# A change to a kernel

A Trainium2 kernel in raw Bass. Each change is traced through the code before it is run; then its result is given, and at the end why.

## The inputs

The reference program's inputs, by name, type and shape:

~~~text
x: float32 [4, 256, 128]
ctx_512: float32 [4, 1601, 64]
L0_attn_Wq: float32 [128, 256]
L0_attn_Wk: float32 [128, 256]
L0_attn_Wv: float32 [128, 256]
L0_attn_Wo: float32 [256, 128]
L0_xattn_Wk: float32 [128, 128]
L0_xattn_bk: float32 [128]
L0_xattn_Wq: float32 [128, 128]
L0_xattn_bq: float32 [128]
L0_xattn_Wv: float32 [128, 128]
L0_xattn_bv: float32 [128]
L0_xattn_Wck: float32 [64, 128]
L0_xattn_bck: float32 [128]
L0_xattn_Wcq: float32 [128, 128]
L0_xattn_bcq: float32 [128]
L0_xattn_Wcv: float32 [64, 128]
L0_xattn_bcv: float32 [128]
L0_xattn_Wp: float32 [128, 128]
L0_xattn_bp: float32 [128]
L0_ffn_gate_W: float32 [8, 128]
L0_ffn_W_gate: float32 [8, 512, 128]
L0_ffn_W_up: float32 [8, 512, 128]
L0_ffn_W_down: float32 [8, 128, 512]
L1_attn_w_qkv: float32 [3072, 128]
L1_attn_w_fproj: float32 [64, 32]
L1_attn_b_fproj: float32 [64]
L1_attn_w_out: float32 [128, 1024]
L1_attn_b_out: float32 [128]
L1_xattn_ln1_g: float32 [128]
L1_xattn_ln1_b: float32 [128]
L1_xattn_ln2_g: float32 [128]
L1_xattn_ln2_b: float32 [128]
L1_xattn_a1_wq: float32 [16, 128, 32]
L1_xattn_a1_wk: float32 [16, 128, 32]
L1_xattn_a1_wv: float32 [16, 128, 32]
L1_xattn_a1_li1_w: float32 [512, 128]
L1_xattn_a1_li1_b: float32 [128]
L1_xattn_a1_lnx_g: float32 [128]
L1_xattn_a1_lnx_b: float32 [128]
L1_xattn_a1_lny_g: float32 [128]
L1_xattn_a1_lny_b: float32 [128]
L1_xattn_a1_ln3_g: float32 [128]
L1_xattn_a1_ln3_b: float32 [128]
L1_xattn_a1_li2_w: float32 [128, 512]
L1_xattn_a1_li2_b: float32 [512]
L1_xattn_a1_li3_w: float32 [512, 128]
L1_xattn_a1_li3_b: float32 [128]
L1_xattn_a2_wq: float32 [16, 128, 32]
L1_xattn_a2_wk: float32 [16, 64, 32]
L1_xattn_a2_wv: float32 [16, 64, 32]
L1_xattn_a2_li1_w: float32 [512, 128]
L1_xattn_a2_li1_b: float32 [128]
L1_xattn_a2_lnx_g: float32 [128]
L1_xattn_a2_lnx_b: float32 [128]
L1_xattn_a2_lny_g: float32 [64]
L1_xattn_a2_lny_b: float32 [64]
L1_xattn_a2_ln3_g: float32 [128]
L1_xattn_a2_ln3_b: float32 [128]
L1_xattn_a2_li2_w: float32 [128, 512]
L1_xattn_a2_li2_b: float32 [512]
L1_xattn_a2_li3_w: float32 [512, 128]
L1_xattn_a2_li3_b: float32 [128]
L1_ffn_centroids: float32 [8, 128]
L1_ffn_ln_g: float32 [8, 128]
L1_ffn_ln_b: float32 [8, 128]
L1_ffn_w1: float32 [8, 512, 128]
L1_ffn_b1: float32 [8, 512]
L1_ffn_w2: float32 [8, 128, 512]
L1_ffn_b2: float32 [8, 128]
~~~

## The kernel

This version passes the check below. Parts that the changes do not touch are left out, as marked.

~~~python
import itertools
from contextlib import ExitStack
import numpy as np
import concourse.bass as bass
from concourse import mybir
F32 = mybir.dt.float32
BF16 = mybir.dt.bfloat16
ALU = mybir.AluOpType
ACT = mybir.ActivationFunctionType
AX = mybir.AxisListType
P = 128
B = 4
N = 256
C = 128
CC = 64
T_CTX = 1601
KT_CTX = -(-T_CTX // P)
TAIL = T_CTX - (KT_CTX - 1) * P
NT = B * N // P
H = 16
BH = B * H
E = 8
F = 512
FB = F // P
# ... lines 25 to 28 left out
EXP_LN = "natural_log_exp_and_others"
# ... lines 30 to 37 left out
    def at(self, n):
        return n + self.base
    def passed(self, n):
        self.base += n
class K:
    def __init__(self):
        self.sems = {}
def columns(widths):
    at, n = {}, 0
    for name, w in widths:
        at[name] = (n, w)
# ... lines 49 to 53 left out
W1, W1_N = columns([("q", 1024), ("qr", 1024), ("k", 1024), ("kr", 1024), ("v", 1024), ("o", 1024),
                    ("cos", N), ("sin", N)])
WF, WF_N = columns([("fp", 128), ("fourier", N)])
# ... lines 57 to 74 left out
def stage_setup(nc, k, ctx, d):
    def sb(name, shape, dt=F32):
        return ctx.enter_context(nc.sbuf_tensor(name, shape, dt))
    k.ps = ctx.enter_context(nc.psum_tensor("ps", [P, 8, 512], F32))
    k.x = sb("x", [P, NT, C])
    k.xT = sb("xT", [P, NT * P])
    k.ident = sb("ident", [P, P])
    k.identb = sb("identb", [P, P], BF16)
# ... lines 83 to 85 left out
    k.ones = sb("ones", [P, P])
# ... lines 87 to 99 left out
        k.sems[name] = Sem(ctx, nc, name)
    sems = k.sems
    with nc.Block() as block:
        @block.sync
        def _(sp):
            for s in sems.values():
                sp.sem_inc(s.s, CREDIT)
            sp.dma_start(k.col[:, :], d["col"]).then_inc(sems["loaded"].s, 16)
            sp.dma_start(k.row[:, :], d["row"].broadcast_to([P, ROW_N])).then_inc(sems["loaded"].s, 16)
            sp.dma_start(k.x[:, :, :], d["x"].rearrange("(t p) c -> p t c", p=P)).then_inc(sems["loaded"].s, 16)
    with nc.Block() as block:
        @block.sync
        def _(sp):
            sp.wait_ge(sems["loaded"].s, sems["loaded"].at(48))
# ... lines 114 to 140 left out
def stage_norm(nc, k, src, dst, gain=None, shift=None):
    vec, act = k.sems["vec"], k.sems["act"]
# ... lines 143 to 168 left out
        def _(a):
            a.preload_act_table_set(EXP_LN)
            a.wait_ge(vec.s, vec.at(2))
            a.activation(k.ln_lg[:, :], k.ln_mv[:, :, 1], ACT.Ln, bias=k.eps[:, 0:1]).then_inc(act.s, 1)
            a.wait_ge(act.s, act.at(1))
            a.activation(k.ln_rs[:, :], k.ln_lg[:, :], ACT.Exp, scale=-0.5).then_inc(act.s, 1)
# ... lines 175 to 177 left out
    mm, read = k.sems["mm"], k.sems["read"]
    with nc.Block() as block:
        @block.tensor
        def _(pe):
            for t in range(NT):
                ins = pe.transpose(k.ps[:, t // 4, (t % 4) * P:(t % 4 + 1) * P], src[:, t, :], k.ident[:, :])
                if t % 4 == 3:
                    ins.then_inc(mm.s, 1)
# ... lines 186 to 201 left out
        def _(sp):
            for dst, src in moves:
                sp.dma_start(dst, src).then_inc(loaded.s, 16)
            sp.wait_ge(loaded.s, loaded.at(16 * len(moves)))
    loaded.passed(16 * len(moves))
class Scratch:
    def __init__(self, nc, name, D, T, which, exact=False, thin=False):
        self.D, self.T = D, T
# ... lines 210 to 214 left out
        shape = (3, BH * D, T) if thin else (self.passes, BH * D, self.spp, T)
# ... lines 216 to 232 left out
    def store(self, sp, sem, row0, tile, col0, width):
        if self.thin:
            sp.dma_start(self.ap[:, bass.ds(row0, P), col0:col0 + width].rearrange("a r t -> r a t"),
                         tile[:, :, :]).then_inc(sem.s, 16)
            return
        for ps, slot, n, part, rep in self.moves:
            i = tile[:, part:part + 1, :].broadcast_to([P, n, width]) if rep else tile[:, part:part + n, :]
            sp.dma_start(self.ap[ps, bass.ds(row0, P), slot:slot + n, col0:col0 + width], i).then_inc(sem.s, 16)
    def load_pairs(self, sp, sem, dst, s, G, low):
        R = self.R
        v = self.ap[0].rearrange("r s t -> (r s) t")[bass.ds(s * (G * R), G * R), :].rearrange(
            "(g two r) t -> two r g t", two=2, g=G // 2)
        for half in range(2):
# ... lines 246 to 248 left out
    def load(self, sp, sem, dst, s, G):
        D, R = self.D, self.R
# ... lines 251 to 257 left out
        for ps in range(self.passes):
# ... lines 259 to 262 left out
        self.D, self.T = D, T
# ... lines 264 to 267 left out
    def store(self, sp, sem, b, t0, n, tile):
        sp.dma_start(self.ap[bass.ds(b * self.NB, self.NB), t0:t0 + n, :].rearrange("k t c -> t k c"),
                     tile[0:n, :].rearrange("p (k c) -> p k c", c=P)).then_inc(sem.s, 16)
RING = 4
LAG = 2
def stage_project(nc, k, name, heads, values):
    mm, read, act, vec, pool = (k.sems[n] for n in ("mm", "read", "act", "vec", "pool"))
    wrote = [k.sems["wrote%d" % n] for n in range(RING)]
    vwrote = [k.sems["vwrote%d" % n] for n in range(RING)]
    units = [(item, c) for item in heads for c in range(2)]
    U = len(units)
    NV = NT if values else 0
    stored = [0] * RING
    before = []
# ... lines 282 to 284 left out
    if values:
        vsrc, vw, vbias, vals = values
        D, DP = vals.D, vals.DP
    with ExitStack() as ctx:
        full = ctx.enter_context(nc.sbuf_tensor(name + "_full", [P, RING, 512], F32))
# ... lines 290 to 296 left out
                    def _(v):
                        v.memset(vt[:, :, :], 1.0)
# ... lines 299 to 346 left out
            def _(g):
                for u in range(U):
                    g.wait_ge(vec.s, vec.at(firsts(u)))
                    g.tensor_tensor(rest[:, u % RING, :], full[:, u % RING, :], part[:, u % RING, 0, :],
                                    ALU.subtract).then_inc(pool.s, 1)
# ... lines 352 to 376 left out
def stage_attention(nc, k, name, T, scale, mask, qs, ks, vals, out):
# ... lines 378 to 383 left out
    NSH = 1 if fp32 else 2
# ... lines 385 to 388 left out
    NS = BH // G
# ... lines 390 to 407 left out
    PIECES = 2 if NSL == 2 else 4
    (scores, scores_read, negmax, shift_t, shift_in, st_ready, exp_done, probs_used, out_read,
     masked, vec, filled, divided, inverted) = (k.sems[n] for n in (
         "scores", "scores_read", "negmax", "shift_t", "shift_in", "st_ready", "exp_done", "probs_used",
         "out_read", "masked", "vec", "filled", "divided", "inverted"))
# ... lines 413 to 420 left out
    with ExitStack() as ctx:
        def sb(n, shape, dtype=F32):
            return ctx.enter_context(nc.sbuf_tensor(name + "_" + n, shape, dtype))
# ... lines 424 to 429 left out
        prob = sb("prob", [P, 2, 1024])
        pm = sb("pm", [P, 2, 2, G, P]) if mask == "after" else None
        mxp = sb("mxp", [P, 2 * G, 4]) if cross else None
        mx = sb("mx", [P, 2, 2 * G])
        negm = sb("negm", [P, 2, 2 * G, NSH], dt)
        sums = sb("sums", [P, 2, 2 * N])
# ... lines 436 to 449 left out
        with nc.Block() as block:
# ... lines 451 to 483 left out
            def _(pe):
                def score_slot(s, buf, j):
# ... lines 486 to 491 left out
                    qt, g0, ng, c = slots[j]
# ... lines 493 to 509 left out
                def shift_rows(s, buf):
# ... lines 511 to 542 left out
                def weigh(s, buf, grp, between=()):
# ... lines 544 to 551 left out
                    for kt in groups[grp]:
                        rows = tile_rows(kt)
                        last = kt == KT - 1
                        for ones in (False,) if folded else (False, True):
                            for g in range(G):
# ... lines 557 to 560 left out
                                if ones or mask != "after":
                                    ins = pe.matmul(o[:, q0:N], w, pr, start=(kt == 0 and not ones), stop=last,
                                                    skip_group_check=True)
# ... lines 564 to 566 left out
                                if kt == 1:
                                    ins = pe.matmul(o[:, 0:P], w, pr[:, 0:P], start=False, stop=last,
                                                    skip_group_check=True)
# ... lines 570 to 615 left out
            def _(v):
                def maxima(s, buf, between=None):
                    v.wait_ge(negmax.s, (s - 1) + negmax.base)
                    held = 0
                    for j, slot in enumerate(slots):
# ... lines 621 to 627 left out
                        qt, g0, ng, c = slot
# ... lines 629 to 638 left out
                    high = negm[:, buf % 2, :, 0]
# ... lines 640 to 652 left out
                def invert(s, buf, piece):
                    if piece == 0 and not folded:
                        v.wait_ge(out_read.s, (s + 1) + out_read.base)
                    w_ = N // PIECES
# ... lines 657 to 660 left out
                def both(s, buf, more=True):
# ... lines 662 to 683 left out
            def _(a):
                def shift(s, buf):
# ... lines 686 to 692 left out
                def step(s, buf, more=True):
                    for grp in range(NG):
# ... lines 695 to 698 left out
                        a.wait_ge(probs_used.s, (s * NG + (grp - 1)) + probs_used.base)
                        banks = k.ps[:, 2 + 2 * ring:4 + 2 * ring, :].rearrange("p a b -> p (a b)")
                        a.activation(prob[0:rows, ring, 0:n], banks[0:rows, 0:n], ACT.Exp,
                                     scale=scale).then_inc(exp_done.s, 1)
                        if grp == min(1, NG - 1) and more:
                            shift(s + 1, (buf + 1) % NBUF)
                    a.wait_ge(divided.s, (s - 1) + divided.base)
                    a.wait_ge(probs_used.s, (s + 1) * NG + probs_used.base)
                    n = N if folded else 2 * N
                    a.activation(sums[:, buf % 2, 0:n], k.ps[:, 6, 0:n], ACT.Copy).then_inc(out_read.s, 1)
# ... lines 709 to 713 left out
            def _(g_):
                if folded:
                    g_.memset(sums[:, :, 0:N], 0.0).then_inc(filled.s, 1)
                    g_.wait_ge(filled.s, filled.at(1))
                if RS > R:
                    for r in (32, 64):
                        g_.memset(qb[r:r + 32, :, :, :, :], 0.0).then_inc(filled.s, 1)
                if paired:
                    for r in (SR, 64 + SR):
                        g_.memset(qz[r:r + NSH, :, :, :], 0.0).then_inc(filled.s, 1)
                    g_.memset(ones_of_k(64 + SR), ONES).then_inc(filled.s, 1)
                if RS == R and not paired:
                    g_.memset(kb[SR:SR + NSH, :, 0, :, :] if fp32 else ones_of_k(SR), 1.0 if fp32 else ONES).then_inc(
                        filled.s, 1)
                g_.wait_ge(filled.s, filled.at(NF))
                def masks(s, buf):
                    keep = k.keep_kq[:, :].unsqueeze(1).broadcast_to([P, G, P])
                    for kt in range(2):
                        ring = (buf * NG + kt) % 2
                        g_.wait_ge(exp_done.s, (s * NG + (kt + 1)) + exp_done.base)
                        g_.wait_ge(probs_used.s, (s * NG + (kt - 1)) + probs_used.base)
                        i = prob[:, ring, :].rearrange("p (g n) -> p g n", g=G)
                        g_.tensor_tensor(pm[:, ring, kt, :, :], i[:, :, kt * P:(kt + 1) * P], keep,
                                         ALU.mult).then_inc(masked.s, 1)
                def divide(s, buf):
                    g_.wait_ge(inverted.s, (s + 1) + inverted.base)
                    g_.tensor_tensor(out[:, bass.ds(s * N, N)], sums[:, buf % 2, 0:N], sums[:, buf % 2, N:2 * N],
                                     ALU.mult).then_inc(divided.s, 1)
                def both(s, buf, more=True):
# ... lines 743 to 750 left out
    for s_, n_ in [(scores, NS * NSL + 3 * folded), (scores_read, NS * NSL + 3 * folded), (negmax, NS),
                   (shift_t, NS), (shift_in, NS), (st_ready, NS * NG), (exp_done, NS * NG),
                   (probs_used, NS * NG), (out_read, NS), (divided, NS), (inverted, NS),
                   (masked, NS * NG if mask == "after" else 0), (vec, VI * NS), (filled, NF), (vfilled, NVF)] \
            + [(o, NS // NBUF * 16 * NDMA) for o in ops] + [(o, NS // 2 * 16 * NVD) for o in arrived]:
        s_.passed(n_)
def stage_output(nc, k, terms, w, bias):
    mm2, vec = k.sems["mm2"], k.sems["vec"]
    nb = w.shape[1] // C
    with nc.Block() as block:
        @block.gpsimd
        def _(g):
            if bias is not None:
                g.tensor_tensor(k.x[:, :, :], k.x[:, :, :], bias.unsqueeze(1).broadcast_to([P, NT, C]),
                                ALU.add).then_inc(k.sems["pool"].s, 1)
        @block.tensor
        def _(pe):
            for t in range(NT):
                todo = [(o, j) for o in terms for j in range(nb)]
                for n, (o, j) in enumerate(todo):
                    c0 = ((t // 2) * nb + j) * N + (t % 2) * P
                    ins = pe.matmul(k.ps[:, t // 4, (t % 4) * P:(t % 4 + 1) * P], o[:, c0:c0 + P],
                                    w[:, j * C:(j + 1) * C], start=(n == 0), stop=(n == len(todo) - 1))
                if t % 4 == 3:
                    ins.then_inc(mm2.s, 1)
        @block.vector
        def _(v):
            if bias is not None:
                v.wait_ge(k.sems["pool"].s, k.sems["pool"].at(1))
            for half in range(2):
                v.wait_ge(mm2.s, mm2.at(half + 1))
                xs = k.x[:, half * 4:half * 4 + 4, :].rearrange("p t c -> p (t c)")
                v.tensor_tensor(xs, k.ps[:, half, :], xs, ALU.add).then_inc(vec.s, 1)
    mm2.passed(2)
# ... lines 785 to 802 stand in the diff
                pe.matmul(k.ps[:, 7, 0:N], sub(wf, WF, "fp", 32), sub(wf, WF, "fourier", 32),
                          start=True, stop=True).then_inc(mm.s, 1)
            @block.scalar
            def _(a):
                a.wait_ge(mm.s, mm.at(1))
                a.activation(fenc[:, :], k.ps[:, 7, 0:N], ACT.Identity,
# ... lines 809 to 879 stand in the diff
        self.max_at, self.made_at = {}, {}
        self.reads = []
        self.groups = groups
        for s in range(-2, groups):
            for p in range(STEPS):
                late = []
                if 0 <= s + 2 < groups and p < 4:
                    late.append(("key", s + 2, p))
                if 0 <= s + 1 < groups and 2 <= p < 6:
                    late.append(("value", s + 1, p - 2))
                if 0 <= s + 1 < groups and p == STEPS - 1:
                    late.append(("shift", s + 1, 0))
                m = [("max", s + 1, n) for n in range(*MAX_AT[p])] if 0 <= s + 1 < groups else []
                early, m = m[0:3], m[3:]
# ... lines 894 to 902 left out
        self.index = {slot: n for n, slot in enumerate(self.reads)}
# ... lines 904 to 911 left out
def stage_context_rows(nc, k, name, ctx_rows, gain, shift, cT):
    mm, read, act, vec, loaded = (k.sems[n] for n in ("mm", "read", "act", "vec", "loaded"))
    W = KT_CTX * P
    order = (0, 2, 1, 3)
    with ExitStack() as ctx:
        def sb(n, shape, dtype=F32):
            return ctx.enter_context(nc.sbuf_tensor(name + "_" + n, shape, dtype))
        rows = sb("rows", [P, B, KT_CTX, CC])
        square = sb("square", [P, 2, KT_CTX, CC])
        both = sb("both", [P, 2, KT_CTX, 2 * CC])
# ... lines 922 to 924 left out
            def _(g):
                g.memset(rows[:, :, KT_CTX - 1, :], 0.0)
        with nc.Block() as block:
            @block.sync
            def _(sp):
                for n, b in enumerate(order):
                    src = ctx_rows[b * T_CTX:(b + 1) * T_CTX, :]
                    sp.dma_start(rows[:, b, 0:KT_CTX - 1, :], src[0:T_CTX - TAIL, :].rearrange(
                        "(t p) c -> p t c", p=P)).then_inc(loaded.s, 16)
                    sp.dma_start(rows[0:TAIL, b, KT_CTX - 1, :], src[T_CTX - TAIL:T_CTX, :]).then_inc(loaded.s, 16)
                    sp.wait_ge(loaded.s, loaded.at(32 * (n + 1)))
            @block.vector
            def _(v):
                def over(a, b):
                    return a[:, b, :].unsqueeze(2).broadcast_to([P, KT_CTX, CC])
                for n, b in enumerate(order):
                    v.wait_ge(loaded.s, loaded.at(32 * (n + 1)))
                    v.tensor_reduce(total[:, b, :], rows[:, b, :, :], AX.X, ALU.add).then_inc(vec.s, 1)
                    v.wait_ge(vec.s, vec.at(6 * n + 1))
                    v.tensor_scalar(mean[:, b, :], total[:, b, :], 1.0 / CC, None, ALU.mult).then_inc(vec.s, 1)
                    v.wait_ge(vec.s, vec.at(6 * n + 2))
                    v.tensor_tensor(rows[:, b, :, :], rows[:, b, :, :], over(mean, b), ALU.subtract).then_inc(vec.s, 1)
                    v.wait_ge(act.s, act.at(3 * n + 1))
                    v.tensor_reduce(total[:, b, :], square[:, n % 2, :, :], AX.X, ALU.add).then_inc(vec.s, 1)
                    v.wait_ge(vec.s, vec.at(6 * n + 4))
                    v.tensor_scalar(var[:, b, :], total[:, b, :], 1.0 / CC, None, ALU.mult).then_inc(vec.s, 1)
                    v.wait_ge(act.s, act.at(3 * n + 3))
                    half = b // 2
                    v.tensor_tensor(both[:, b % 2, :, half * CC:(half + 1) * CC], rows[:, b, :, :], over(rs, b),
                                    ALU.mult).then_inc(vec.s, 1)
                for i in range(2):
                    for q in range(4):
                        w = 512 if q < 3 else P
                        v.wait_ge(mm.s, mm.at(4 * i + q + 1))
                        v.tensor_scalar(cT[:, i * W + q * 512:i * W + q * 512 + w], k.ps[:, 4 * i + q, 0:w], gain, shift,
                                        ALU.mult, ALU.add).then_inc(read.s, 1)
# ... lines 961 to 984 left out
def stage_queries(nc, k, srcT, w, full, high, low):
    mm, act, vec = (k.sems[n] for n in ("mm", "act", "vec"))
    units = [(j, c) for j in range(4) for c in range(2)]
    with nc.Block() as block:
        @block.tensor
        def _(pe):
            for u, (j, c) in enumerate(units):
                pe.matmul(k.ps[:, u, :], w[:, j * P:(j + 1) * P], srcT[:, c * 512:(c + 1) * 512],
                          start=True, stop=True).then_inc(mm.s, 1)
        @block.scalar
        def _(a):
            for u, (j, c) in enumerate(units):
                a.wait_ge(mm.s, mm.at(u + 1))
                a.activation(full[:, j, c * 512:(c + 1) * 512], k.ps[:, u, :], ACT.Copy).then_inc(act.s, 1)
        @block.vector
        def _(v):
            for u, (j, c) in enumerate(units):
                cols = slice(c * 512, (c + 1) * 512)
                v.wait_ge(act.s, act.at(u + 1))
                v.tensor_copy(high[:, j, cols], full[:, j, cols]).then_inc(vec.s, 1)
                v.wait_ge(vec.s, vec.at(2 * u + 1))
                v.tensor_tensor(low[:, j, cols], full[:, j, cols], high[:, j, cols], ALU.subtract).then_inc(vec.s, 1)
# ... lines 1007 to 1009 left out
def stage_cross(nc, k, name, scale, cT, wk, wv, q, qh, ql, out):
    NS = B * 4
    G = 4
# ... lines 1013 to 1015 left out
     split, vec, filled) = (k.sems[n] for n in (
         "scores", "scores_read", "shift_t", "shift_in", "negmax", "st_ready", "exp_done", "probs_used", "out_read",
         "act", "inverted", "divided", "pool", "vec", "filled"))
# ... lines 1019 to 1024 left out
    def half(s):
# ... lines 1026 to 1028 left out
    with ExitStack() as ctx:
        def sb(n, shape, dtype=F32):
            return ctx.enter_context(nc.sbuf_tensor(name + "_" + n, shape, dtype))
# ... lines 1032 to 1037 left out
        prob = sb("prob", [P, 2, G, 512])
        onesb = sb("onesb", [P, P], BF16)
        shiftT = sb("shiftT", [P, 2, N], BF16)
        negm = sb("negm", [P, 2, 2 * G, 32], BF16)
        mxp = sb("mxp", [P, 2 * G, 4])
        mx = sb("mx", [P, 2 * G])
        sums = sb("sums", [P, 2, 2 * N])
        inv = sb("inv", [P, 2, N])
        with nc.Block() as block:
            @block.gpsimd
            def _(g_):
                g_.memset(negm[:, :, :, :], 0.0)
                g_.memset(onesb[:, :], 1.0)
            @block.scalar
            def _(a):
                a.preload_act_table_set(EXP_LN)
        with nc.Block() as block:
            @block.tensor
            def _(pe):
# ... lines 1057 to 1064 left out
                def ring(slot):
# ... lines 1066 to 1069 left out
                    if kind == "max":
                        qt, g, c = n // 16, n // 4 % 4, n % 4
# ... lines 1072 to 1111 left out
                def weigh(s, p):
# ... lines 1113 to 1138 left out
            def _(v):
                for s in range(NS):
                    for n in range(32):
                        slot = ("max", s, n)
                        qt, g, c = n // 16, n // 4 % 4, n % 4
# ... lines 1144 to 1151 left out
                    high, low = negm[:, s % 2, :, 0], negm[:, s % 2, :, 1]
# ... lines 1153 to 1157 left out
            def _(a):
                def exponent(s, p):
# ... lines 1160 to 1165 left out
                    a.activation(prob[0:rows, n % 2, :, 0:w], k.ps[0:rows, 2:6, 0:w], ACT.Exp,
                                 scale=scale).then_inc(exp_done.s, 1)
# ... lines 1168 to 1211 left out
                def divide(s):
                    g_.wait_ge(inverted.s, inverted.at(s + 1))
                    g_.wait_ge(out_read.s, out_read.at(s + 1))
                    g_.tensor_tensor(out[:, s * N:(s + 1) * N], sums[:, s % 2, 0:N], inv[:, s % 2, :],
                                     ALU.mult).then_inc(divided.s, 1)
# ... lines 1217 to 1239 left out
    for s_, n_ in ((scores, 32 * NS), (scores_read, 32 * NS), (made, 9 * NS), (taken, 9 * NS), (negmax, NS),
                   (st_ready, STEPS * NS), (exp_done, STEPS * NS), (probs_used, STEPS * NS), (out_read, NS),
                   (logged, NS), (inverted, NS), (divided, NS), (split, 2 * NS), (vec, 2 * NS),
                   (ops[0], 8 * NDMA * NS), (ops[1], 8 * NDMA * NS)):
        s_.passed(n_)
def stage_context(nc, k, name, wk, wv, kbias, vbias, scratch, vals, cT, pitch):
    D, DP = vals.D, vals.DP
# ... lines 1247 to 1257 left out
    kmm, vmm, act, vec, pool, read = (k.sems[n] for n in ("mm", "mm2", "act", "vec", "pool", "read"))
    wrote = [k.sems["wrote%d" % n] for n in range(RING)]
    vwrote = [k.sems["vwrote%d" % n] for n in range(RING)]
    ND = 16 * scratch.stores
    with ExitStack() as ctx:
        def sb(n, shape, dtype=F32):
            return ctx.enter_context(nc.sbuf_tensor(name + "_" + n, shape, dtype))
        rest = sb("rest", [P, RING, 401])
        part = sb("part", [P, RING, 3, 401], BF16)
        vt = sb("vt", [P, RING, H * DP])
# ... lines 1268 to 1270 left out
                def _(v):
                    v.memset(vt[:, :, :], 1.0)
# ... lines 1273 to 1333 left out
            def _(g):
                for n in range(NK):
                    W = widths[keys[n][2]]
                    g.wait_ge(act.s, act.at(seconds(n, NK)))
                    g.tensor_tensor(part[:, n % RING, 2, 0:W], rest[:, n % RING, 0:W], part[:, n % RING, 1, 0:W],
                                    ALU.subtract).then_inc(pool.s, 1)
# ... lines 1340 to 1368 left out
    mm, vec = k.sems["mm"], k.sems["vec"]
    with nc.Block() as block:
        @block.tensor
        def _(pe):
            for t in range(NT):
                ins = pe.matmul(k.ps[:, 0, t * E:(t + 1) * E], k.xT[:, t * P:(t + 1) * P], w, start=True, stop=True)
            ins.then_inc(mm.s, 1)
        @block.vector
        def _(v):
            v.wait_ge(mm.s, mm.at(1))
            v.tensor_scalar(dst[:, :, :].rearrange("p t e -> p (t e)"), k.ps[:, 0, 0:NT * E], scale, None,
                            ALU.mult).then_inc(vec.s, 1)
    mm.passed(1)
    vec.passed(1)
def stage_sinkhorn(nc, k, la):
    mm, vec, act = k.sems["mm"], k.sems["vec"], k.sems["act"]
    REST = SINK_ITERS - 1
    with ExitStack() as ctx:
        def sb(n, shape):
            return ctx.enter_context(nc.sbuf_tensor("sink_" + n, shape, F32))
# ... lines 1389 to 1467 left out
def stage_top(nc, k, name, score, weight, top, gains=None):
    vec = k.sems["vec"]
    with ExitStack() as ctx:
        def sb(n, shape):
            return ctx.enter_context(nc.sbuf_tensor(name + "_" + n, shape, F32))
# ... lines 1473 to 1503 left out
def stage_experts(nc, k, name, srcT, w_in, w_down, weight, gated):
    mm, mm2, read, act, vec = (k.sems[n] for n in ("mm", "mm2", "read", "act", "vec"))
    weights = (k.sems["weights0"], k.sems["weights1"])
    nw = 2 if gated else 1
    U = 2 * FB
    with ExitStack() as ctx:
        def sb(n, shape, dtype=F32):
            return ctx.enter_context(nc.sbuf_tensor(name + "_" + n, shape, dtype))
# ... lines 1512 to 1611 left out
def stage_expert_bias(nc, k, weight, b2):
    mm, read = k.sems["mm"], k.sems["read"]
# ... lines 1614 to 1627 left out
            def _(v):
                v.wait_ge(mm.s, mm.at(1))
                v.tensor_copy(wT[:, :], k.ps[0:E, 0:2, :].rearrange("p a b -> p (a b)")).then_inc(read.s, 1)
                v.wait_ge(mm.s, mm.at(2))
                v.tensor_tensor(k.x[:, :, :].rearrange("p t c -> p (t c)"),
                                k.ps[:, 2:4, :].rearrange("p a b -> p (a b)"),
                                k.x[:, :, :].rearrange("p t c -> p (t c)"), ALU.add).then_inc(read.s, 1)
    mm.passed(2)
    read.passed(2)
def stage_mlp(nc, k, name, srcT, w2, b2, w3, bias):
    mm, mm2, act, vec = (k.sems[n] for n in ("mm", "mm2", "act", "vec"))
# ... lines 1639 to 1642 left out
            def _(g):
                g.tensor_tensor(k.x[:, :, :], k.x[:, :, :], bias.unsqueeze(1).broadcast_to([P, NT, C]), ALU.add)
            @block.tensor
            def _(pe):
                for u in range(2 * FB):
                    c, f = u // FB, u % FB
                    pe.wait_ge(act.s, act.at(u - 3))
                    pe.matmul(k.ps[:, u % 4, :], w2[:, f * P:(f + 1) * P], srcT[:, c * 512:(c + 1) * 512],
                              start=True, stop=True).then_inc(mm.s, 1)
            @block.scalar
            def _(a):
                for u in range(2 * FB):
                    c, f = u // FB, u % FB
                    a.wait_ge(mm.s, mm.at(u + 1))
                    a.activation(hid[:, f, c * 512:(c + 1) * 512], k.ps[:, u % 4, :], ACT.Gelu,
                                 bias=b2[:, f:f + 1]).then_inc(act.s, 1)
# ... lines 1659 to 1662 left out
            def _(pe):
                for t in range(NT):
                    for f in range(FB):
                        ins = pe.matmul(k.ps[:, t // 4, (t % 4) * P:(t % 4 + 1) * P], hid[:, f, t * P:(t + 1) * P],
                                        w3[:, f * C:(f + 1) * C], start=(f == 0), stop=(f == FB - 1))
                    if t % 4 == 3:
                        ins.then_inc(mm2.s, 1)
            @block.vector
            def _(v):
                for half in range(2):
                    v.wait_ge(mm2.s, mm2.at(half + 1))
                    xs = k.x[:, half * 4:half * 4 + 4, :].rearrange("p t c -> p (t c)")
                    v.tensor_tensor(xs, k.ps[:, half, :], xs, ALU.add).then_inc(vec.s, 1)
    mm2.passed(2)
    vec.passed(2)
def stage_add(nc, k, dst, a, b=None):
    with nc.Block() as block:
        @block.gpsimd
        def _(g):
            if b is None:
                g.tensor_copy(dst[:, :, :], a[:, :, :])
            else:
                g.tensor_tensor(dst[:, :, :], a[:, :, :], b[:, :, :], ALU.add)
def stage_sigmoid_of_best(nc, k, logits, best, weight):
    vec, act = k.sems["vec"], k.sems["act"]
    with nc.Block() as block:
        @block.vector
        def _(v):
            v.tensor_reduce(best[:, :], logits[:, :, :], AX.X, ALU.max).then_inc(vec.s, 1)
            v.wait_ge(act.s, act.at(1))
            v.tensor_scalar(best[:, :], best[:, :], 1.0, None, ALU.add).then_inc(vec.s, 1)
# ... lines 1694 to 1699 left out
        def _(a):
            a.wait_ge(vec.s, vec.at(1))
            a.activation(best[:, :], best[:, :], ACT.Exp, scale=-1.0).then_inc(act.s, 1)
    vec.passed(3)
    act.passed(1)
def decoder(nc, d, out):
    k = K()
    with ExitStack() as whole:
        def sb_in(ctx, name, shape, dtype=F32):
            return ctx.enter_context(nc.sbuf_tensor(name, shape, dtype))
# ... lines 1710 to 1715 left out
        with ExitStack() as ctx:
# ... lines 1717 to 1731 left out
            with ExitStack() as c2:
# ... lines 1733 to 1737 left out
                heads = [(k.xT, sub(w0, W0, "xq"), col("xq"), q1, 0),
                         (k.xT, sub(w0, W0, "xk"), col("xk"), k1, 0),
                         (k.xT, sub(w0, W0, "xcq"), col("xcq"), qc, 0)]
                stage_project(nc, k, "p1", heads, (k.xT, sub(w0, W0, "xv"), row("xv"), v1))
                with ExitStack() as c3:
                    cT0 = sb_in(c3, "cT0", [P, B * T_CTX])
# ... lines 1744 to 1746 left out
                stage_attention(nc, k, "a1", N, 8 ** -0.5, "causal", q1, k1, v1, o1)
                stage_attention(nc, k, "ac", T_CTX, 8 ** -0.5, None, qc, kc, vc, oc)
                stage_output(nc, k, [o1, oc], sub(w0, W0, "xp"), row("xp"))
            stage_norm(nc, k, k.x, k.x)
            stage_transpose(nc, k, k.x, [(k.xT, None, None)])
            with ExitStack() as c2:
                plan = sb_in(c2, "plan", [P, NT, E])
                kept = sb_in(c2, "kept", [P, NT, E])
                weight = sb_in(c2, "weight0", [P, NT, E])
                stage_logits(nc, k, sub(w0, W0, "gate"), plan, -1.0 / SINK_EPS)
                stage_sinkhorn(nc, k, plan)
                stage_add(nc, k, kept, plan)
                stage_top(nc, k, "top0", plan, weight, 2,
                          [kept[:, :, r:r + 1].broadcast_to([P, NT, E]) for r in range(2)])
                stage_experts(nc, k, "e0", k.xT, d["e0_in"], d["e0_down"], weight, True)
            stage_norm(nc, k, k.x, k.x)
        stage_transpose(nc, k, k.x, [(k.xT, None, None)])
        with ExitStack() as ctx:
# ... lines 1765 to 1775 stand in the diff
            wx = sb_in(ctx, "wx", [P, WX_N])
            wc1 = sb_in(ctx, "wc1", [P, WC1_N])
            xx = sb_in(ctx, "xx", [P, NT, C])
            keep = sb_in(ctx, "keep", [P, NT, C])
            z = sb_in(ctx, "z", [P, NT, C])
            yT = sb_in(ctx, "yT", [P, NT * P])
            cent = sb_in(ctx, "cent", [P, E])
            lny = COL["a2lny_g"][0]
            stage_load(nc, k, [(k.col[CC:P, lny:lny + 2], d["col"][0:CC, lny:lny + 2]), (cent[:, :], d["cent"]), (wc1[0:CC, :], d["wc1"]), (wc1[CC:P, :], d["wc1"])])
            stage_add(nc, k, xx, k.x)
            for unit in ("a1", "a2"):
                ln = "ln1" if unit == "a1" else "ln2"
                stage_load(nc, k, [(wx[:, :], d["w" + unit])])
                stage_norm(nc, k, k.x, k.x, row(ln + "_g"), row(ln + "_b"))
                stage_add(nc, k, keep, k.x)
                stage_norm(nc, k, k.x, z)
                with ExitStack() as c2:
                    oo = sb_in(c2, unit + "o", [P, BH // 4 * N])
                    if unit == "a1":
                        qs, ks = (Scratch(nc, unit + which, 32, N, which) for which in "qk")
                        vv = Values(nc, unit + "v", 32, N)
                        stage_transpose(nc, k, z, [(k.xT, col(unit + "lnx_g"), col(unit + "lnx_b")),
                                                   (yT, col(unit + "lny_g"), col(unit + "lny_b"))])
                        qa, ka = WX["q"][0], WX["k"][0]
                        heads = [(k.xT, wx[:, qa + j * P:qa + (j + 1) * P], None, qs, j * P) for j in range(4)]
                        heads += [(yT, wx[:, ka + j * P:ka + (j + 1) * P], None, ks, j * P) for j in range(4)]
                        stage_project(nc, k, "p" + unit, heads, (yT, sub(wx, WX, "v"), None, vv))
# ... lines 1803 to 1837 left out
            def _(sp):
                o = k.sems["out"]
                sp.dma_start(out.rearrange("(t p) c -> p t c", p=P), k.x[:, :, :]).then_inc(o.s, 16)
                sp.wait_ge(o.s, o.at(16))
def layout(i):
# ... lines 1843 to 1867 left out
    turn = np.concatenate([np.arange(1, hd, 2), np.arange(0, hd, 2)])
# ... lines 1869 to 1875 left out
    d["wf"] = pack(WF, WF_N, {"fp": np.tile(i["L1_attn_w_fproj"].T, (1, 2)), "fourier": fourier}, 32)
# ... lines 1877 to 1926 left out
~~~

## The check

Each version is built for the chip and then run in the instruction-level simulator with its race detector on. The run must end, and the outputs must be finite and agree with the reference within bounds. A version can fail by a data race, a semaphore race, a deadlock, NaN or inf, wrong values, a read of memory that it has not written, or a refusal by the build. The simulator fills memory that was never written with NaN and refuses most reads of bytes that still belong to an earlier tile.

## Change 1, to the kernel above

~~~diff
--- before.py
+++ after.py
@@ -785,18 +785,17 @@
     vec.passed(2)
     if bias is not None:
         k.sems["pool"].passed(1)
-def stage_project_rotary(nc, k, w1, wf, qs, ks, values):
-    mm, read, vec, pool, act = (k.sems[n] for n in ("mm", "read", "vec", "pool", "act"))
-    wrote = (k.sems["wrote0"], k.sems["wrote1"])
-    D = 64
+def stage_project_rotary(nc, k, w1, wf, q, kk, vv):
+    mm, mm2, act, vec, turn, pool = (k.sems[n] for n in ("mm", "mm2", "act", "vec", "read", "pool"))
     units = [(which, j, c) for which in "qk" for j in range(8) for c in range(2)]
     vunits = [(t, half) for t in range(NT) for half in range(2)]
-    vwrote = [k.sems["vwrote%d" % n] for n in range(RING)]
+    U, DEEP = len(units), 3
+    alone = [u % 3 == 2 for u in range(U)]
+    done_by_pool = [sum(1 + alone[i] for i in range(u + 1)) for u in range(U)]
+    done_by_vec = [sum(not alone[i] for i in range(u + 1)) for u in range(U)]
     with ExitStack() as ctx:
-        vt = ctx.enter_context(nc.sbuf_tensor("rot_vt", [P, RING, H * D], F32))
         fenc = ctx.enter_context(nc.sbuf_tensor("fenc", [P, N], F32))
-        turned = ctx.enter_context(nc.sbuf_tensor("turned", [P, 2, 2, 512], F32))
-        full = ctx.enter_context(nc.sbuf_tensor("rot_full", [P, 2, 512], F32))
+        turned = ctx.enter_context(nc.sbuf_tensor("turned", [P, DEEP, 2, 512], F32))
         with nc.Block() as block:
             @block.tensor
             def _(pe):
@@ -809,71 +808,232 @@
                              bias=sub(k.col, COL, "fp")).then_inc(act.s, 1)
         mm.passed(1)
         act.passed(1)
+        def place(u):
+            which, j, c = units[u]
+            o = (q if which == "q" else kk)[:, j, c * 512:(c + 1) * 512]
+            return o, o.rearrange("p (b n) -> p b n", b=2)
+        f3 = fenc[:, :].unsqueeze(1).broadcast_to([P, 2, N])
         with nc.Block() as block:
             @block.tensor
             def _(pe):
                 for u, (which, j, c) in enumerate(units):
-                    pe.wait_ge(vec.s, vec.at(2 * (u - 1)))
+                    if u > 1:
+                        pe.wait_ge(turn.s, turn.at(2 * (u - 1)))
                     for r, suffix in enumerate(("", "r")):
                         a0 = W1[which + suffix][0] + j * P
                         ins = pe.matmul(k.ps[:, (u % 2) * 2 + r, :], w1[:, a0:a0 + P],
                                         k.xT[:, c * 512:(c + 1) * 512], start=True, stop=True)
                     ins.then_inc(mm.s, 1)
-                for u, (t, half) in enumerate(vunits):
-                    pe.wait_ge(act.s, act.at(u - 3))
-                    a0 = W1["v"][0] + half * 512
-                    pe.matmul(k.ps[:, 4 + u % 4, :], k.xT[:, t * P:(t + 1) * P], w1[:, a0:a0 + 512],
-                              start=True, stop=True).then_inc(mm.s, 1)
+                    if u % 2 == 1:
+                        n = u // 2
+                        t, half = vunits[n]
+                        if n >= 4:
+                            pe.wait_ge(act.s, act.at(n - 3))
+                        a0 = W1["v"][0] + half * 512
+                        pe.matmul(k.ps[:, 4 + n % 4, :], k.xT[:, t * P:(t + 1) * P], w1[:, a0:a0 + 512],
+                                  start=True, stop=True).then_inc(mm2.s, 1)
             @block.vector
             def _(v):
-                for u, (which, j, c) in enumerate(units):
+                def join(u):
+                    if not alone[u]:
+                        v.wait_ge(pool.s, pool.at(done_by_pool[u]))
+                        v.wait_ge(turn.s, turn.at(2 * u + 2))
+                        o = place(u)[0]
+                        v.tensor_tensor(o, turned[:, u % DEEP, 0, :], turned[:, u % DEEP, 1, :],
+                                        ALU.add).then_inc(vec.s, 1)
+                for u in range(U):
                     v.wait_ge(mm.s, mm.at(u + 1))
-                    v.wait_ge(pool.s, pool.at(2 * (u - 1)))
+                    if u >= DEEP:
+                        v.wait_ge(pool.s, pool.at(done_by_pool[u - DEEP]))
+                        v.wait_ge(vec.s, vec.at(done_by_vec[u - DEEP]))
                     for r, table in enumerate(("cos", "sin")):
-                        v.tensor_tensor(turned[:, u % 2, r, :].rearrange("p (b n) -> p b n", b=2),
+                        v.tensor_tensor(turned[:, u % DEEP, r, :].rearrange("p (b n) -> p b n", b=2),
                                         k.ps[:, (u % 2) * 2 + r, :].rearrange("p (b n) -> p b n", b=2),
                                         sub(w1, W1, table).unsqueeze(1).broadcast_to([P, 2, N]),
-                                        ALU.mult).then_inc(vec.s, 1)
+                                        ALU.mult).then_inc(turn.s, 1)
+                    if u > 0:
+                        join(u - 1)
+                join(U - 1)
             @block.gpsimd
             def _(g):
-                for u, (which, j, c) in enumerate(units):
-                    g.wait_ge(vec.s, vec.at(2 * u + 2))
-                    g.wait_ge(wrote[u % 2].s, wrote[u % 2].at(16 * (u // 2)))
-                    g.tensor_tensor(full[:, u % 2, :], turned[:, u % 2, 0, :], turned[:, u % 2, 1, :],
-                                    ALU.add).then_inc(pool.s, 1)
-                    g.wait_ge(pool.s, pool.at(2 * u + 1))
-                    f3 = full[:, u % 2, :].rearrange("p (b n) -> p b n", b=2)
-                    g.tensor_tensor(f3, f3, fenc[:, :].unsqueeze(1).broadcast_to([P, 2, N]),
-                                    ALU.add).then_inc(pool.s, 1)
+                for u in range(U):
+                    g.wait_ge(turn.s, turn.at(2 * u + 1))
+                    t3 = turned[:, u % DEEP, 0, :].rearrange("p (b n) -> p b n", b=2)
+                    g.tensor_tensor(t3, t3, f3, ALU.add).then_inc(pool.s, 1)
+                    if alone[u]:
+                        g.wait_ge(turn.s, turn.at(2 * u + 2))
+                        g.wait_ge(pool.s, pool.at(done_by_pool[u] - 1))
+                        g.tensor_tensor(place(u)[0], turned[:, u % DEEP, 0, :], turned[:, u % DEEP, 1, :],
+                                        ALU.add).then_inc(pool.s, 1)
             @block.scalar
             def _(a):
-                for u, (t, half) in enumerate(vunits):
-                    a.wait_ge(mm.s, mm.at(len(units) + u + 1))
-                    a.wait_ge(vwrote[t % RING].s, vwrote[t % RING].at(16 * (t // RING)))
-                    a.activation(vt[:, t % RING, half * 512:(half + 1) * 512], k.ps[:, 4 + u % 4, :],
+                for n, (t, half) in enumerate(vunits):
+                    a.wait_ge(mm2.s, mm2.at(n + 1))
+                    a.activation(vv[:, t, half * 512:(half + 1) * 512], k.ps[:, 4 + n % 4, :],
                                  ACT.Copy).then_inc(act.s, 1)
-            @block.sync
-            def _(sp):
-                for u, (which, j, c) in enumerate(units):
-                    sp.wait_ge(pool.s, pool.at(2 * u + 2))
-                    dst = (qs if which == "q" else ks).ap[0].rearrange("(b r) s t -> r b (s t)", b=B)
-                    sp.dma_start(dst[j * P:(j + 1) * P, 2 * c:2 * c + 2, :],
-                                 full[:, u % 2, :].rearrange("p (b n) -> p b n", b=2)).then_inc(wrote[u % 2].s, 16)
-                for t in range(NT):
-                    sp.wait_ge(act.s, act.at(2 * t + 2))
-                    values.store(sp, vwrote[t % RING], t // 2, (t % 2) * P, P, vt[:, t % RING, :])
-                for n in range(2):
-                    sp.wait_ge(wrote[n].s, wrote[n].at(16 * len(units) // 2))
-                for n in range(RING):
-                    sp.wait_ge(vwrote[n].s, vwrote[n].at(16 * NT // RING))
-    mm.passed(len(units) + len(vunits))
-    vec.passed(2 * len(units))
-    pool.passed(2 * len(units))
+    mm.passed(U)
+    mm2.passed(len(vunits))
+    turn.passed(2 * U)
+    vec.passed(done_by_vec[-1])
+    pool.passed(done_by_pool[-1])
     act.passed(len(vunits))
-    for w_ in vwrote:
-        w_.passed(16 * NT // RING)
-    for n in range(2):
-        wrote[n].passed(16 * len(units) // 2)
+def stage_wide(nc, k, name, scale, q, kk, vv, out):
+    NS, D = B * 8, 64
+    (scores, scores_read, negmax, shift_t, shift_in, st_ready, exp_done, probs_used, sums_used, out_read, logged, inverted,
+     divided, added, vec) = (k.sems[n] for n in (
+         "scores", "scores_read", "negmax", "shift_t", "shift_in", "st_ready", "exp_done", "probs_used", "mm2", "out_read",
+         "act", "inverted", "divided", "pool", "vec"))
+    with ExitStack() as ctx:
+        def sb(n, shape, dtype=F32):
+            return ctx.enter_context(nc.sbuf_tensor(name + "_" + n, shape, dtype))
+        prob = sb("prob", [P, 3, 2, 2, N])
+        both = sb("both", [P, 2, 2, N])
+        onesb = sb("onesb", [P, P], BF16)
+        shiftT = sb("shiftT", [P, 2, N], BF16)
+        negm = sb("negm", [P, 2, 4, D], BF16)
+        mx = sb("mx", [P, 2, 4])
+        sums = sb("sums", [P, 2, 2 * N])
+        inv = sb("inv", [P, 2, N])
+        def head(h):
+            return slice(D * h, D * h + D)
+        def at(s):
+            return s // 8, s % 8
+        with nc.Block() as block:
+            @block.gpsimd
+            def _(g_):
+                g_.memset(negm[:, :, :, :], 0.0)
+            @block.vector
+            def _(v):
+                v.memset(onesb[:, :], 1.0)
+            @block.scalar
+            def _(a):
+                a.preload_act_table_set(EXP_LN)
+        with nc.Block() as block:
+            @block.tensor
+            def _(pe):
+                def plain_scores(s):
+                    b, j = at(s)
+                    if s > 0:
+                        pe.wait_ge(scores_read.s, scores_read.at(2 * s))
+                    for qt in range(2):
+                        for h in range(2):
+                            ins = pe.matmul(k.ps[:, h, qt * N:(qt + 1) * N], q[head(h), j, b * N + qt * P:b * N + (qt + 1) * P],
+                                            kk[head(h), j, b * N:(b + 1) * N], start=True, stop=True)
+                            if qt == 1:
+                                ins.then_inc(scores.s, 1)
+                def shift_rows(s):
+                    pe.wait_ge(negmax.s, negmax.at(s + 1))
+                    pe.wait_ge(shift_in.s, shift_in.at(s))
+                    for qt in range(2):
+                        for h in range(2):
+                            ins = pe.matmul(k.ps[head(h), 7, qt * P:(qt + 1) * P], negm[:, s % 2, 2 * h + qt, :],
+                                            k.identb[:, :], start=True, stop=True)
+                    ins.then_inc(shift_t.s, 1)
+                def transposed_scores(s):
+                    b, j = at(s)
+                    if s > 1:
+                        pe.wait_ge(exp_done.s, exp_done.at(s - 1))
+                    pe.wait_ge(shift_in.s, shift_in.at(s + 1))
+                    for t in range(2):
+                        for h in range(2):
+                            pe.matmul(k.ps[:, 2 + s % 2 * 2 + h, t * N:(t + 1) * N],
+                                      kk[head(h), j, b * N + t * P:b * N + (t + 1) * P], q[head(h), j, b * N:(b + 1) * N],
+                                      start=True, stop=False)
+                        for h in range(2):
+                            ins = pe.matmul(k.ps[:, 2 + s % 2 * 2 + h, t * N:(t + 1) * N], onesb[head(h), :],
+                                            shiftT[head(h), s % 2, :], start=False, stop=True)
+                    ins.then_inc(st_ready.s, 1)
+                def weigh(s):
+                    b, j = at(s)
+                    pe.wait_ge(exp_done.s, exp_done.at(s + 1))
+                    pe.wait_ge(out_read.s, out_read.at(s))
+                    for t in range(2):
+                        for h in range(2):
+                            ins = pe.matmul(k.ps[head(h), 6, 0:N], vv[:, 2 * b + t, j * P + h * D:j * P + (h + 1) * D],
+                                            prob[:, s % 3, h, t, :], start=(t == 0), stop=(t == 1), skip_group_check=True)
+                    ins.then_inc(probs_used.s, 1)
+                    pe.wait_ge(added.s, added.at(s + 1))
+                    for h in range(2):
+                        ins = pe.matmul(k.ps[head(h), 6, N:2 * N], k.ones[:, 0:D], both[:, s % 2, h, :],
+                                        start=False, stop=True, skip_group_check=True)
+                    ins.then_inc(sums_used.s, 1)
+                for s in range(-3, NS):
+                    if 0 <= s + 2 < NS:
+                        shift_rows(s + 2)
+                    if s + 3 < NS:
+                        plain_scores(s + 3)
+                    if s >= 0:
+                        weigh(s)
+                    if 0 <= s + 2 < NS:
+                        transposed_scores(s + 2)
+            @block.vector
+            def _(v):
+                for s in range(NS):
+                    for h in range(2):
+                        v.wait_ge(scores.s, scores.at(2 * s + h + 1))
+                        v.tensor_reduce(mx[:, s % 2, 2 * h:2 * h + 2], k.ps[:, h, :].rearrange("p (q n) -> p q n", q=2),
+                                        AX.X, ALU.max).then_inc(scores_read.s, 1)
+                    v.wait_ge(scores_read.s, scores_read.at(2 * s + 2))
+                    if s > 1:
+                        v.wait_ge(shift_t.s, shift_t.at(s - 1))
+                    high, low = negm[:, s % 2, :, 0], negm[:, s % 2, :, 1]
+                    v.tensor_scalar(high, mx[:, s % 2, :], -1.0, None, ALU.mult).then_inc(vec.s, 1)
+                    v.wait_ge(vec.s, vec.at(s + 1))
+                    v.scalar_tensor_tensor(out=low, in0=mx[:, s % 2, :], scalar=-1.0, in1=high,
+                                           op0=ALU.mult, op1=ALU.subtract).then_inc(negmax.s, 1)
+            @block.scalar
+            def _(a):
+                def exponent(s):
+                    a.wait_ge(st_ready.s, st_ready.at(s + 1))
+                    if s > 2:
+                        a.wait_ge(probs_used.s, probs_used.at(s - 2))
+                        a.wait_ge(added.s, added.at(s - 2))
+                    b0 = 2 + s % 2 * 2
+                    a.activation(prob[:, s % 3, :, :, :].rearrange("p h t n -> p (h t n)"),
+                                 k.ps[:, b0:b0 + 2, :].rearrange("p a b -> p (a b)"), ACT.Exp,
+                                 scale=scale).then_inc(exp_done.s, 1)
+                def shift(s):
+                    a.wait_ge(shift_t.s, shift_t.at(s + 1))
+                    if s > 1:
+                        a.wait_ge(st_ready.s, st_ready.at(s - 1))
+                    a.activation(shiftT[:, s % 2, :], k.ps[:, 7, 0:N], ACT.Copy).then_inc(shift_in.s, 1)
+                def results(s):
+                    a.wait_ge(sums_used.s, sums_used.at(s + 1))
+                    if s > 1:
+                        a.wait_ge(divided.s, divided.at(s - 1))
+                    a.activation(sums[:, s % 2, N:2 * N], k.ps[:, 6, N:2 * N], ACT.Ln).then_inc(logged.s, 1)
+                    a.activation(sums[:, s % 2, 0:N], k.ps[:, 6, 0:N], ACT.Copy).then_inc(out_read.s, 1)
+                    a.wait_ge(logged.s, logged.at(s + 1))
+                    a.activation(inv[:, s % 2, :], sums[:, s % 2, N:2 * N], ACT.Exp, scale=-1.0).then_inc(inverted.s, 1)
+                for s in range(-3, NS):
+                    if 0 <= s + 2 < NS:
+                        shift(s + 2)
+                    if s >= 0:
+                        results(s)
+                    if 0 <= s + 2 < NS:
+                        exponent(s + 2)
+            @block.gpsimd
+            def _(g_):
+                def add(s):
+                    g_.wait_ge(exp_done.s, exp_done.at(s + 1))
+                    if s > 1:
+                        g_.wait_ge(sums_used.s, sums_used.at(s - 1))
+                    g_.tensor_tensor(both[:, s % 2, :, :], prob[:, s % 3, :, 0, :], prob[:, s % 3, :, 1, :],
+                                     ALU.add).then_inc(added.s, 1)
+                def divide(s):
+                    g_.wait_ge(inverted.s, inverted.at(s + 1))
+                    g_.wait_ge(out_read.s, out_read.at(s + 1))
+                    g_.tensor_tensor(out[:, s * N:(s + 1) * N], sums[:, s % 2, 0:N], inv[:, s % 2, :],
+                                     ALU.mult).then_inc(divided.s, 1)
+                for s in range(NS):
+                    add(s)
+                    if s > 0:
+                        divide(s - 1)
+                divide(NS - 1)
+    for s_, n_ in ((scores, 2 * NS), (scores_read, 2 * NS), (negmax, NS), (shift_t, NS), (shift_in, NS), (st_ready, NS),
+                   (exp_done, NS), (probs_used, NS), (sums_used, NS), (out_read, NS), (logged, NS), (inverted, NS),
+                   (divided, NS), (added, NS), (vec, NS)):
+        s_.passed(n_)
 class Turns:
     def __init__(self, groups, tiles):
         self.slots = {}
@@ -1765,11 +1925,11 @@
             w1 = sb_in(ctx, "w1", [P, W1_N])
             wf = sb_in(ctx, "wf", [32, WF_N])
             o2 = sb_in(ctx, "o2", [P, BH // 2 * N])
-            q2, k2 = Scratch(nc, "q2", 64, N, "q", True), Scratch(nc, "k2", 64, N, "k", True)
-            v2 = Values(nc, "v2", 64, N)
             stage_load(nc, k, [(w1[:, :], d["w1"]), (wf[:, :], d["wf"])])
-            stage_project_rotary(nc, k, w1, wf, q2, k2, v2)
-            stage_attention(nc, k, "a2", N, 64 ** -0.5, None, q2, k2, v2, o2)
+            with ExitStack() as c2:
+                q2, k2, v2 = (sb_in(c2, n, [P, 8, B * N]) for n in ("q2", "k2", "v2"))
+                stage_project_rotary(nc, k, w1, wf, q2, k2, v2)
+                stage_wide(nc, k, "a2", 64 ** -0.5, q2, k2, v2, o2)
             stage_output(nc, k, [o2], sub(w1, W1, "o"), row("out"))
         stage_norm(nc, k, k.x, k.x)
         with ExitStack() as ctx:
~~~

### Trace

1. Hunks in order.
 - `stage_project_rotary`: operands become SBUF tensors `q, kk, vv`; `turned` gets `DEEP = 3` slots; `vt` and `full` go; `mm2` and `read` (as `turn`) are added, `wrote`/`vwrote` dropped.
 - Its main block: banks 0-3 for q/k, 4-7 for v; adds are shared between vector and gpsimd by `alone`; the sync stores go.
 - `stage_wide` is new: banks 0-1 plain scores, 2-5 transposed scores, 6 results, 7 shift rows; fifteen semaphores.
 - `decoder`: `q2, k2, v2` become `[P, 8, B * N]` tensors; `stage_wide` replaces `stage_attention` "a2".

2. Rotary counts. `alone` holds for u = 2, 5, ..., 29, ten of 32, so `done_by_pool[-1]` is 42 and `done_by_vec[-1]` is 22. Gpsimd issues 32 `t3` adds plus 10 full adds; vector issues 22 joins and 64 turns. These equal the `passed` amounts. `mm` rises 32, `mm2` 16 (u odd), `act` 16. Each semaphore has one incrementing engine in the block.

3. Rotary PSUM. At u=2 the PE waits `turn.at(2 * (u - 1))` = 2, both reads of u=0 from banks 0-1. At u=31 it waits 60, units 0..29. For v, n=4 waits `act.at(1)`, so bank 4 has been read; n=15 waits 12, unit 11, also bank 7. Bank 7 also held the `fenc` product, but its reader is in the earlier Block. No bank has a reader while it is written.

4. Does `turned` get overwritten early? Unit 3 reuses slot 0: vector waits `pool.at(done_by_pool[0])` = 1 and `vec.at(done_by_vec[0])` = 1, so `t3` and join(0) are done. Unit 5 reuses slot 2 of the alone unit 2: `done_by_pool[2]` = 4, which includes gpsimd's full add, the last reader. Unit 31 reuses slot 1 of unit 28: pool 29+9 = 38 and vec 20, where join(28) is number 20. Held.

 In-place `t3` starts at `turn.at(2 * u + 1)`, while vector may be writing half r=1; the slices are disjoint. For alone u, gpsimd waits both the second half and `done_by_pool[u] - 1`, its own `t3`. Join waits both pool and turn. The same-engine reads thus have semaphores, as the Trainium skill's Vector page requires.

5. Can this block stall? Vector at u=1 does the turns, then join(0), which needs gpsimd `t3(0)`, which needs only turn 1. The PE needs turns through u-2. ACT needs only `mm2`. No later action is awaited, so the loop advances through join(31); 31 % 3 = 1, so that one is a real add.

6. Values. The old sum was (cos part + sin part) + `fenc`; the new one is (cos part + `fenc`) + sin part, the same up to rounding. `place(u)` puts feature j*128+p at column b*256+n, since `c * 512` spans two batches. `vv[:, t, ...]` holds token tile t, so `vv[:, 2 * b + t, j * P + h * D...]` gives keys t*128.. of batch b, head 2j+h. Q, k and v agree on the head. All 8192 columns of each are written: 8 x 2 x 512 for q and k, 8 x 2 x 512 for v.

7. `stage_wide` orientation. Plain scores put queries on partitions, keys on columns; `mx` slot 2h+qt takes the max over 256 keys. `high` is -mx in bf16, `low` is -mx - high. The product of `negm[:, s % 2, 2 * h + qt, :]` with `identb` puts high in row 64h, low in row 64h+1, zeros elsewhere, because `negm` was memset. `onesb[head(h), :]` then adds high+low to each key row, and `scale` applies to the difference. Correct.

8. PSUM bits. In banks 2-5, t=0 starts, accumulates and ends before t=1's start clears the bank; t=0 columns need no further add. In bank 6 the t=0 matmuls start per head, on quadrants 0-1 and 2-3. The t=1 matmuls accumulate. The `k.ones` matmul has `start=False` on columns N:2N: are those bits stale from step s-1? The t=0 start covers the whole 2 KiB bank on those quadrants, as the Trainium skill's PSUM page says, so the bits are clear and it overwrites. Good at s=0 too.

9. Two row tiles in one bank would collide by that page. Plain scores: bank h only from rows `head(h)`. Transposed scores and the shift add: bank 2+..+h, again only rows `head(h)`. Banks 6 and 7 use all 128 rows, with column tiles differing, which is allowed. No collision.

10. Pipeline, by hand.
 - s=-3: the PE does plain(0).
 - s=-2: shift_rows(0) waits negmax 1; plain(1) waits `scores_read.at(2)`; transposed(0) waits `shift_in` 1, from ACT shift(0).
 - s=0: shift_rows(2) waits negmax 3; vector s=2 waits `shift_t.at(1)`, done. Weigh(0) needs exp 1 and added 1. ACT runs shift(2), results(0) (needs weigh(0)), exponent(2) (needs transposed(2)); the PE has the same order.
 - s=3: exponent(5) waits `probs_used.at(3)` and `added.at(3)`, step 2, prob slot 2. Weigh(3) needs add(3), behind divide(1) on gpsimd, which needs results(1), behind.
 - s=31: only weigh and results remain; gpsimd ends with divide(31).
 No cycle.

11. Buffer reuse. `shiftT[s%2]` waits `st_ready.at(s-1)`, transposed(s-2). `both` waits `sums_used.at(s-1)`, weigh(s-2). `sums` and `inv` wait `divided.at(s-1)`, divide(s-2). `negm` waits `shift_t.at(s-1)`. Bank 7 waits `shift_in.at(s)`, banks 0-1 `scores_read.at(2 * s)`, banks 2-5 `exp_done.at(s-1)`. `mx` slot 0 at s=2 follows scores of plain(2), which the PE issues after its negmax 2 wait.

 Bank 6: weigh(s) waits `out_read`, carried by the Copy after the Ln. Is the Ln's read finished? ScalarE is a strict FIFO by the Trainium skill, and both operations are on it; the Copy's end follows the Ln's read. This is the thinnest ordering here.

12. Operands. Gpsimd touches only SBUF. `scalar_tensor_tensor` has two SBUF inputs at partition 0. Vector's turns have one PSUM input. Row and column tiles start at 0 or 64. `o2` has 8192 columns = 32 x 256, and block b*8+j is what `stage_output` reads with nb=8. Contents of `k.ones` and `identb` are set in lines left out.

13. Space: w1 26624, wf 1536, o2 32768, q2/k2/v2 98304, `stage_wide` 24864: 184096 bytes. About 28 KB of 208 KiB is left for the fixed tensors; x and xT take 8192, and `ROW_N` is in lines left out, so the total cannot be formed. Some risk stays.

14. Forecast: no printed line gives a fault. The riskiest new access is the rewrite of bank 6 by weigh(s), closed by `pe.wait_ge(out_read.s, out_read.at(s))` after the FIFO Ln and Copy. Space is the remaining doubt. The version is expected to pass.

Verdict before the run: it passes the check (chance of passing: 80 in 100).

### Result

The version passed the check. It also gave the right result on a Trainium2 chip.

## Why change 1 passed

A near version failed with a data race:

~~~text
RaceCondition: Single-core race (core 0)
READ(turned) without proper synchronization with prior op WRITE(turned) which is DVE instruction #1403, but this READ is only synchronized with DVE instructions through #1402.
Prior Instruction I-9316 : DVE TensorTensor out=[dt.float32@turned_set+512:[[3072, 128], [1, 512]]] in=[dt.float32@ps_set+512:[[4096, 128], [1, 512]], dt.float32@w1_set+6400:[[6656, 128], [0, 2], [1, 256]]] op=AluOpType.mult  update:S[read]++1
[cut]
~~~

From that version to this one:

~~~diff
--- before.py
+++ after.py
@@ -838,4 +838,5 @@
                     if not alone[u]:
                         v.wait_ge(pool.s, pool.at(done_by_pool[u]))
+                        v.wait_ge(turn.s, turn.at(2 * u + 2))
                         o = place(u)[0]
                         v.tensor_tensor(o, turned[:, u % DEEP, 0, :], turned[:, u % DEEP, 1, :],
~~~

The easiest place to break was `join` on vector. It reads both halves of a `turned` slot that vector itself wrote.

`v.wait_ge(pool.s, pool.at(done_by_pool[u]))` covers only the first half. Gpsimd's `t3` add starts at `turn.at(2 * u + 1)`, so its completion proves the cos product done and says nothing of the sin product. `v.wait_ge(turn.s, turn.at(2 * u + 2))` supplies the second half.

The near version lacks just that wait. Its message names a write to `turned_set+512` from `ps_set+512` and `w1_set+6400`. These are half 1 of slot 0, bank 1, and the `sin` table (6 x 1024 + 256 = 6400). The read was ordered only through #1402, likely the cos product before it. The reader is not printed; likely it is `join(0)`.

The rule comes from the message and the Trainium skill's Vector page: queue order does not make a same-engine read after write safe. That page also saw one intervening Vector op remove the staleness. Most joins follow two later products; `join(U - 1)` follows its own products with only the add of `join(30)` between. Harm from the near version on a chip is not run.

In alone units gpsimd has its own `turn.at(2 * u + 2)` wait.

The trace in hindsight. Step 4 decided it: "Join waits both pool and turn", with the reason that same-engine reads need semaphores; the near version fails without that turn wait. Recounted: 42 and 22 for the pool and vector totals, 38 and 20 at unit 28, 24864 bytes for `stage_wide`, and 184096 in all. Step 14 named the bank 6 rewrite as the riskiest access, while the near run shows the margin at `join`. Step 13 left space open because `ROW_N` is not printed, and step 12 left open the contents of `k.ones` and `identb`; the pass settles both for this build and check. The reported chip run agrees with the result.

To carry over. When a Vector op reads two slices that Vector wrote and another engine updates only one, check for a wait on the other slice's own write: the helper's semaphore proves only what the helper waited for.
